# A change to a kernel

A Trainium2 kernel in raw Bass. Each change is traced through the code before it is run; then its result is given, and at the end why.

## The inputs

From the reference program:

~~~python
kernel_name = 'mk_gnn_ffn_d1_gnn_r16_01e7d6'
~~~

The reference program's inputs, by name, type and shape:

~~~text
x: float32 [625, 512]
src: int32 [10625]
dst: int32 [10625]
L0_gnn_eps: float32 []
L0_gnn_W1: float32 [512, 1024]
L0_gnn_b1: float32 [1024]
L0_gnn_g1: float32 [1024]
L0_gnn_be1: float32 [1024]
L0_gnn_W2: float32 [1024, 512]
L0_gnn_b2: float32 [512]
L0_gnn_g2: float32 [512]
L0_gnn_be2: float32 [512]
L0_ffn_Wr: float32 [512, 64]
L0_ffn_sWg: float32 [2, 512, 512]
L0_ffn_sWu: float32 [2, 512, 512]
L0_ffn_sWd: float32 [2, 512, 512]
L0_ffn_Wg: float32 [64, 512, 512]
L0_ffn_Wu: float32 [64, 512, 512]
L0_ffn_Wd: float32 [64, 512, 512]
~~~

## The kernel

This version passes the check below. Parts that the changes do not touch are left out, as marked.

~~~python
import concourse.bass as bass
from concourse import mybir
from contextlib import ExitStack
f32 = mybir.dt.float32
f32r = mybir.dt.float32r
bf16 = mybir.dt.bfloat16
i16 = mybir.dt.int16
i32 = mybir.dt.int32
u32 = mybir.dt.uint32
ALU = mybir.AluOpType
ACT = mybir.ActivationFunctionType
AX = mybir.AxisListType
def gnn_moe_kernel(nc, x_in, src_in, dst_in, eps_in, W1, b1, g1, be1, W2, b2, g2, be2,
                   Wr, sWg, sWu, sWd, Wg, Wu, Wd, out):
    N, D = x_in.shape
    NE = src_in.shape[0]
    H = W1.shape[1]
    E = Wg.shape[0]
    NS = sWg.shape[0]
    TOPK = 6
    EPS = 1e-5
    P = 125
    T = N // P
    C = NE // P
    assert N == T * P and NE == C * P and D == 512 and H == 2 * D and E == 64
    KD = D // 128
    KH = H // 128
    U = 11
    CP = -(-C // U) * U
    HALF = 314
    NP = 2 * HALF
    CAP = 88
    TILES = -(-N // CAP)
    ROWS = TILES * CAP
    DUMMY = N
    TAB = DUMMY + CAP
    MAXOV = 128
    NR = 9
    NSH = NS * T
    ITEM0 = 4 + 3 * NS
    ITEMS = ITEM0 + 3 * E
    ctx = ExitStack()
    with ctx:
        base = [-(-nc.sbuf_base // 64) * 64]
        def region(size):
            at = base[0]
            base[0] = at + -(-size // 64) * 64
            assert base[0] <= nc.sbuf_usable_end, base[0]
            return at
        class Region:
            def __init__(self, size):
                self.start, self.end = region(size), 0
                self.end = base[0]
                self.at = self.start
            def rewind(self):
                self.at = self.start
            def place(self, name, shape, dt):
                n = mybir.dt.size(dt)
                for s in shape[1:]:
                    n *= s
                t = nc.alloc_sbuf_tensor_at(name, shape, dt, offset=self.at)
                self.at += -(-n // 32) * 32
                assert self.at <= self.end, (name, self.at - self.end)
                return t
        rMisc = Region(11136)
        rX = Region(T * D * 4)
        rH0 = Region(T * D * 4)
        rAT = Region(T * N * 4)
        rHT = Region(2 * KD * NP * 4 + 64)
# ... lines 70 to 79 left out
        before = m("before", [P, P], bf16)
# ... lines 81 to 92 left out
        after = m("after", [C, 1], f32)
# ... lines 94 to 105 left out
        vtmp = m("vtmp", [128, T], f32)
        marks = m("marks", [1, T + 2], f32)
        bscale = m("bscale", [128, KH + KD], f32)
        bshift = m("bshift", [128, KH + KD], f32)
        ovrow = m("ovrow", [1, 2 * MAXOV + 1], i32)
        lidx = m("lidx", [CAP, 1], i32)
        gidx = [m(f"gidx{i}", [CAP, 1], i32) for i in range(2)]
        sidx = [m(f"sidx{i}", [CAP, 1], i32) for i in range(2)]
        wr_f = m("wr_f", [128, KD, E], f32)
        wr_hi = m("wr_hi", [128, KD, E], f32r)
        wr_lo = m("wr_lo", [128, KD, E], f32r)
        x_sb = rX.place("x_sb", [P, T, D], f32)
        h0 = rH0.place("h0", [P, T, D], f32)
        rH0.rewind()
# ... lines 120 to 147 left out
        ysb = [rWin.place(f"ysb{i}", [CAP, D], f32) for i in range(2)]
# ... lines 149 to 179 left out
        ocol = rOh.place("ocol", [128, 6], f32)
        idx_sb = rOh.place("idx_sb", [CAP, E], i32)
        gate_sb = rOh.place("gate_sb", [CAP, E], f32)
        lcol = rOh.place("lcol", [CAP, 2], f32)
        iota64 = rOh.place("iota64", [128, E], f32)
        rowoff = rOh.place("rowoff", [128, E], f32)
        rHT.rewind()
        src_i = rHT.place("src_i", [C, P], i32)
        dstf = rHT.place("dstf", [C, P], f32)
        srcf = rHT.place("srcf", [C, P], f32)
        zrows = rHT.place("zrows", [CAP, D], f32)
        dst_i = rHT.place("dst_i", [C, P], i32)
        ps = ctx.enter_context(nc.psum_tensor("ps", [128, 8, 512], f32))
        x_tab = nc.dram_tensor("x_tab", [TAB, D], f32, kind="Internal").ap()
        out_tab = nc.dram_tensor("out_tab", [TAB, D], f32, kind="Internal").ap()
        slots = nc.dram_tensor("slots", [E * ROWS, 2], f32, kind="Internal").ap()
        def sem(name):
            return ctx.enter_context(nc.semaphore(name))
        s_edges, s_x, s_vec, s_eps, s_wr = (sem(n) for n in
                                            ("edges_in", "x_in", "vectors_in", "eps_in", "router_in"))
        s_raw = [sem(f"raw_in{i}") for i in range(NR)]
        s_pre = sem("prefilled")
# ... lines 202 to 219 left out
        s_acc = sem("base_sum")
        s_hi, s_lo = sem("weights_hi"), sem("weights_lo")
        s_g, s_u, s_th, s_d, s_tx = (sem(n) for n in ("gate_product", "up_product", "h_T", "down_product", "x_T"))
        s_silu, s_mul, s_hhi, s_hlo, s_y = (sem(n) for n in ("silu_done", "h_done", "h_hi", "h_lo", "y_ready"))
        s_xg = [sem(f"x_gathered{i}") for i in range(2)]
        s_xhi, s_xlo = sem("x_hi"), sem("x_lo")
        s_col = sem("index_column")
        s_go = sem("indirect_let_through")
        s_tab, s_scat, s_lc, s_li, s_out = (sem(n) for n in (
            "out_tab_base", "y_added", "extra_slots_in", "extra_index", "out_done"))
        W1v = W1.rearrange("(k p) n -> p k n", p=128)
        W2v = W2.rearrange("(k p) n -> p k n", p=128)
        first = [W1v[:, :, 0:512], W1v[:, :, 512:1024], W2v[:, 0:KD, :], W2v[:, KD:KH, :]]
        for s in range(NS):
            first += [w[s].rearrange("(k p) n -> p k n", p=128) for w in (sWg, sWu, sWd)]
        experts = [w.rearrange("e (k p) n -> e p k n", p=128) for w in (Wg, Wu, Wd)]
        G_, U_, D_ = 1, 2, 0
        PAIRS = (E - 2) // 2
        SIX = 6
        ROUNDS = (E - 4) // SIX
        assert 3 * SIX % NR == 0 and SIX % 2 == 0 and ROUNDS * SIX == E - 4
        uses = [len([i for i in range(ITEMS) if i % NR == s]) for s in range(NR)]
        def item_of(r, j):
            return ITEM0 + 3 * j - 1 + r
        def slot_of(r, j):
            return item_of(r, j) % NR
        def count_of(r, j, i=None):
            first_round = 16 * (item_of(r, j) // NR + 1)
            return first_round if i is None else i * (16 * 3 * SIX // NR) + first_round
        block = ctx.enter_context(nc.Block())
        @block.sync
        def _(sp):
            sp.dma_start(dst_i[:], dst_in.rearrange("(c p) -> c p", p=P)).then_inc(s_edges, 16)
            sp.dma_start(src_i[:], src_in.rearrange("(c p) -> c p", p=P)).then_inc(s_edges, 16)
            sp.dma_start(x_sb[:], x_in.rearrange("(t p) d -> p t d", p=P)).then_inc(s_x, 16)
            for i in range(2):
                sp.dma_start(raw[i][:], first[i]).then_inc(s_raw[i], 16)
            sp.wait_ge(s_adj, T)
            for i in range(2, ITEM0):
                if i >= NR:
                    sp.wait_ge(s_lo, i - NR + 1)
                if i == 6:
                    sp.wait_ge(s_z, KH + KD)
                if i == 7:
                    sp.wait_ge(s_acc, 1)
                    sp.wait_ge(s_xtab, 16)
                if i == 8:
                    sp.wait_ge(s_dest, 1)
                sp.dma_start(raw[i % NR][:], first[i]).then_inc(s_raw[i % NR], 16)
            for r, i in ((0, ITEM0), (1, ITEM0 + 1)):
                sp.wait_ge(s_lo, i - NR + 1)
                sp.dma_start(raw[i % NR][:], experts[r][0]).then_inc(s_raw[i % NR], 16)
            def load_step(j, c):
                for r in range(3):
                    slot = slot_of(r, c)
                    sp.wait_ge(s_lo, item_of(r, j) - NR + 1)
                    sp.dma_start(raw[slot][:], experts[r][j if r < 2 else j - 1]).then_inc(s_raw[slot], 16)
            for j in range(1, 4):
                load_step(j, j)
            with sp.Fori(0, ROUNDS) as i:
                for c in range(4, 4 + SIX):
                    load_step(i * SIX + c, c)
            sp.wait_ge(s_lo, ITEMS - NR)
            sp.dma_start(raw[(ITEMS - 1) % NR][:], experts[2][E - 1]).then_inc(s_raw[(ITEMS - 1) % NR], 16)
            sp.wait_ge(s_ov, 1)
            total = sp.value_load(ovrow[0:1, 2 * MAXOV:2 * MAXOV + 1], min_val=0, max_val=MAXOV)
            with sp.If(total > 0):
                with sp.Fori(0, total) as o:
                    e = sp.value_load(ovrow[0:1, bass.ds(o, 1)], min_val=0, max_val=E - 1)
                    sp.wait_ge(s_lo, o * 3 + ITEMS)
                    for r in range(3):
                        sp.dma_start(raw[r][:], experts[r][e]).then_inc(s_raw[r], 16)
            sp.wait_ge(s_scat, total * 16 + 16 * E)
            sp.dma_start(out.rearrange("(a b) d -> a (b d)", b=5), out_tab[0:N, :].rearrange("(a b) d -> a (b d)", b=5)).then_inc(s_out, 16)
            sp.wait_ge(s_out, 16)
        @block.gpsimd
        def _(pool):
            g = nc.gpsimd
            g.iota(iota16[:], pattern=[[1, N]], base=0, channel_multiplier=0).then_inc(s_cst, 1)
            g.memset(ident[:], 0.0).then_inc(s_cst, 1)
            pool.wait_ge(s_cst, 2)
# ... lines 301 to 309 left out
            g.iota(lpre[:, :, 0], pattern=[[0, TILES], [1, CAP]], base=DUMMY, channel_multiplier=0,
                   **imp).then_inc(s_cst, 1)
            g.memset(zrows[:], 0.0).then_inc(s_cst, 1)
            pool.wait_ge(s_cst, 10)
            g.dma_start(slots.rearrange("(e r) v -> e (r v)", r=ROWS),
                        lpre[:].rearrange("e r v -> e (r v)")).then_inc(s_pre, 16)
            g.dma_start(x_tab[DUMMY:TAB, :], zrows[:]).then_inc(s_pre, 16)
            g.dma_start(out_tab[DUMMY:TAB, :], zrows[:]).then_inc(s_pre, 16)
            g.memset(before[:], 1.0).then_inc(s_cst, 1)
            pool.wait_ge(s_cst, 11)
            g.affine_select(out=before[:], in_=before[:], compare_op=ALU.is_gt, fill=0.0, base=0,
                            pattern=[[1, P]], channel_multiplier=-1).then_inc(s_cst, 1)
            g.memset(ones_b[:], 1.0).then_inc(s_cst, 1)
            pool.wait_ge(s_xn, T)
            g.dma_start(x_tab[0:N, :].rearrange("(t p) d -> p t d", p=P), xn[:]).then_inc(s_xtab, 16)
            pool.wait_ge(s_z, KH + KD)
            g.iota(iota64[:], pattern=[[1, E]], base=0, channel_multiplier=0, **imp).then_inc(s_cst, 1)
            g.iota(rowoff[:], pattern=[[ROWS, E]], base=0, channel_multiplier=0, **imp).then_inc(s_cst, 1)
            g.iota(pair[:, :, 0].rearrange("p (k t) -> p k t", t=T), pattern=[[0, TOPK], [P, T]], base=0,
                   channel_multiplier=1, **imp).then_inc(s_cst, 1)
            pool.wait_ge(s_dest, 1)
            pool.wait_ge(s_cst, 16)
            pool.wait_ge(s_pre, 48)
            for n in range(TOPK * T):
                g.indirect_dma_start(out=slots, out_offset=bass.IndirectOffsetOnAxis(ap=dest_i[:, n:n + 1].bitcast(u32), axis=0),
                                     in_=pair[:, n, :], in_offset=None).then_inc(s_sct, 16)
            pool.wait_ge(s_sct, 16 * TOPK * T)
            g.dma_start(ltile[:], slots.rearrange("(e r) v -> e r v", r=ROWS)[:, 0:CAP, :]).then_inc(s_lst, 16)
            pool.wait_ge(s_xtab, 16)
            pool.wait_ge(s_idx, 1)
            def gather(j, h, copies):
                g.tensor_copy(gidx[h][:], idx_sb[:, bass.ds(j, 1)]).then_inc(s_col, 1)
                pool.wait_ge(s_col, copies)
                pool.sem_inc(s_go, 1)
                g.indirect_dma_start(out=xg[h][:], out_offset=None, in_=x_tab,
                                     in_offset=bass.IndirectOffsetOnAxis(ap=gidx[h][:].bitcast(u32), axis=0)
                                     ).then_inc(s_xg[h], 16)
            def scatter(j, h, copies):
                g.tensor_copy(sidx[h][:], idx_sb[:, bass.ds(j, 1)]).then_inc(s_col, 1)
                pool.wait_ge(s_col, copies)
                pool.wait_ge(s_y, j + (NSH + 1))
                if not isinstance(j, int) or j >= 1:
                    pool.wait_ge(s_scat, j * 16)
                pool.sem_inc(s_go, 1)
                g.indirect_dma_start(out=out_tab, out_offset=bass.IndirectOffsetOnAxis(ap=sidx[h][:].bitcast(u32), axis=0),
                                     in_=ysb[h][:], in_offset=None, compute_op=ALU.add).then_inc(s_scat, 16)
            gather(0, 0, 1)
            gather(1, 1, 2)
            pool.wait_ge(s_y, NSH)
            g.dma_start(out_tab[0:N, :].rearrange("(t p) d -> p t d", p=P), x_sb[:]).then_inc(s_tab, 16)
            pool.wait_ge(s_tab, 16)
            pool.wait_ge(s_tx, 1)
            gather(2, 0, 3)
            pool.wait_ge(s_tx, 2)
            gather(3, 1, 4)
            pool.wait_ge(s_tx, 3)
            gather(4, 0, 5)
            scatter(0, 0, 6)
            with pool.Fori(0, (E - 6) // 2) as i:
                for h in range(2):
                    pool.wait_ge(s_tx, i * 2 + (h + 4))
                    gather(i * 2 + (5 + h), 1 - h, i * 4 + (7 + 2 * h))
                    scatter(i * 2 + (1 + h), 1 - h, i * 4 + (8 + 2 * h))
            pool.wait_ge(s_tx, E - 2)
            gather(E - 1, 1, 2 * E - 5)
            for j in range(E - 5, E):
                scatter(j, j % 2, E + j + 1)
            pool.wait_ge(s_scat, 16 * E)
            pool.wait_ge(s_ov, 1)
            total = pool.value_load(ovrow[0:1, 2 * MAXOV:2 * MAXOV + 1], min_val=0, max_val=MAXOV)
            with pool.If(total > 0):
                with pool.Fori(0, total) as o:
                    at = pool.value_load(ovrow[0:1, bass.ds(o + MAXOV, 1)], min_val=0, max_val=E * ROWS - CAP)
                    g.dma_start(lcol[:], slots[bass.ds(at, CAP), :]).then_inc(s_lc, 16)
                    pool.wait_ge(s_li, o + 1)
                    pool.sem_inc(s_go, 1)
                    g.indirect_dma_start(out=xg[0][:], out_offset=None, in_=x_tab,
                                         in_offset=bass.IndirectOffsetOnAxis(ap=lidx[:, 0:1].bitcast(u32), axis=0)
                                         ).then_inc(s_xg[0], 16)
                    pool.wait_ge(s_y, o + (NSH + E + 1))
                    pool.sem_inc(s_go, 1)
                    g.indirect_dma_start(out=out_tab, out_offset=bass.IndirectOffsetOnAxis(ap=lidx[:, 0:1].bitcast(u32), axis=0),
                                         in_=ysb[0][:], in_offset=None, compute_op=ALU.add).then_inc(s_scat, 16)
                    pool.wait_ge(s_scat, o * 16 + 16 * (E + 1))
        @block.scalar
        def _(act):
            sc = nc.scalar
            at = 0
            for v, k in ((b1, KH), (g1, KH), (be1, KH), (b2, KD), (g2, KD), (be2, KD)):
                act.dma_start(vrows[at:at + k, :], v.rearrange("(k p) -> k p", p=128)).then_inc(s_vec, 16)
# ... lines 400 to 404 left out
            def split_hi(slot, use, buf):
                act.wait_ge(s_raw[slot], use)
                sc.activation(wt_hi[buf][:], raw[slot][:], ACT.Copy).then_inc(s_hi, 1)
            def a_copy(b):
                act.wait_ge(s_adj, b + 1)
                if b == 0:
                    act.wait_ge(s_pre, 48)
                else:
                    act.wait_ge(s_aT, b)
                q = 2 * (b % 2)
                sc.activation(ablk[:, 0:4 * P], ps[0:P, q, 0:4 * P], ACT.Copy).then_inc(s_ac, 1)
                sc.activation(ablk[:, 4 * P:N], ps[0:P, q + 1, 0:P], ACT.Copy).then_inc(s_ac, 1)
            def at_copy(b):
                act.wait_ge(s_aT, b + 1)
                if b >= 2:
                    act.wait_ge(s_agg, b - 1)
                sc.activation(aT[b % 2][:, 0:4, :], ps[0:P, 4, 0:4 * P].rearrange("p (s n) -> p s n", s=4),
                              ACT.Copy).then_inc(s_atc, 1)
                sc.activation(aT[b % 2][:, 4, :], ps[0:P, 7, 0:P], ACT.Copy).then_inc(s_atc, 1)
            def agg_hi(b):
                act.wait_ge(s_agg, b + 1)
                sc.activation(hT_hi[:, :, b * P:(b + 1) * P],
                              ps[:, 5, 0:KD * P].rearrange("p (k n) -> p k n", k=KD), ACT.Copy).then_inc(s_hhiT, 1)
# ... lines 428 to 442 left out
            def z_copy(i, dst, bias):
                act.wait_ge(s_z, i + 1)
                q = 2 * (i % 2)
                sc.activation(dst.rearrange("p (h n) -> p h n", h=2), ps[:, q:q + 2, 0:HALF], ACT.Identity,
                              bias=vcols[:, bias:bias + 1]).then_inc(s_zc, 1)
# ... lines 448 to 493 left out
            def silu(J, h, m_):
                act.wait_ge(s_g, J + 1)
                if not isinstance(J, int) or J >= 2:
                    act.wait_ge(s_th, J - 1)
                sc.activation(hs[h][0:m_, :], ps[0:m_, 0, :], ACT.Silu).then_inc(s_silu, 1)
            def h_hi(J, m_):
                act.wait_ge(s_th, J + 1)
                if not isinstance(J, int) or J >= 1:
                    act.wait_ge(s_d, J)
                sc.activation(hTj_hi[:, :, 0:m_], ps[:, 3, 0:KD * m_].rearrange("p (k n) -> p k n", k=KD),
                              ACT.Copy).then_inc(s_hhi, 1)
# ... lines 505 to 521 left out
            def x_hi(j, h):
                act.wait_ge(s_tx, j + 1)
                if not isinstance(j, int) or j >= 2:
                    act.wait_ge(s_u, j + (NSH - 1))
                sc.activation(xT_hi[h][:], ps[:, 5, 0:KD * CAP].rearrange("p (k n) -> p k n", k=KD),
                              ACT.Copy).then_inc(s_xhi, 1)
            def y_copy(j, h, gate):
                act.wait_ge(s_d, j + (NSH + 1))
                if not isinstance(j, int) or j >= 2:
                    act.wait_ge(s_scat, j * 16 - 16)
                sc.activation(ysb[h][:], ps[0:CAP, 2, :], ACT.Copy, scale=gate).then_inc(s_y, 1)
            x_hi(0, 0)
            h_hi(NSH - 1, P)
            def step(j, c, i=None):
                J = j + NSH
                h = c % 2
                silu(J, h, CAP)
                if c > 0:
                    h_hi(J - 1, CAP)
                if c < E - 1:
                    x_hi(j + 1, 1 - h)
                    split_hi(slot_of(0, c + 1), count_of(0, c + 1, i), G_)
                    act.wait_ge(s_u, J + 1)
                    split_hi(slot_of(1, c + 1), count_of(1, c + 1, i), U_)
                    act.wait_ge(s_d, J)
                    split_hi(slot_of(2, c + 1), count_of(2, c + 1, i), D_)
                else:
                    act.wait_ge(s_d, J)
                    split_hi((ITEMS - 1) % NR, 16 * uses[(ITEMS - 1) % NR], D_)
                if c > 0:
                    y_copy(j - 1, 1 - h, gate_sb[:, bass.ds(j - 1, 1)])
            for j in range(3):
                step(j, j)
            with act.Fori(0, ROUNDS) as i:
                for c in range(3, 3 + SIX):
                    step(i * SIX + c, c, i)
            step(E - 1, E - 1)
            h_hi(NSH + E - 1, CAP)
            y_copy(E - 1, 1, gate_sb[:, E - 1:E])
            act.wait_ge(s_ov, 1)
            total = act.value_load(ovrow[0:1, 2 * MAXOV:2 * MAXOV + 1], min_val=0, max_val=MAXOV)
            with act.If(total > 0):
                with act.Fori(0, total) as o:
                    for r, buf in enumerate((G_, U_, D_)):
                        act.wait_ge(s_raw[r], o * 16 + 16 * (uses[r] + 1))
                        act.wait_ge(s_d, o + (NSH + E))
                        sc.activation(wt_hi[buf][:], raw[r][:], ACT.Copy).then_inc(s_hi, 1)
                    x_hi(o + E, 0)
                    silu(o + (NSH + E), 0, CAP)
                    h_hi(o + (NSH + E), CAP)
                    act.wait_ge(s_scat, o * 16 + 16 * E)
                    y_copy(o + E, 0, lcol[:, 1:2])
        @block.vector
        def _(dve):
            v = nc.vector
            n_v = [0]
            def link(ins):
                n_v[0] += 1
                ins.then_inc(s_v, 1)
                dve.wait_ge(s_v, n_v[0])
# ... lines 582 to 595 left out
            link(v.tensor_scalar(after[:], pidx[0:C, :], 1.0, None, ALU.add))
            v.tensor_scalar(bounds[:, 0:T], touch[:], fromend[:], None, ALU.mult).then_inc(s_bnd, 1)
            v.tensor_scalar(bounds[:, T:2 * T], touch[:], after[:], None, ALU.mult).then_inc(s_bnd, 1)
            dve.wait_ge(s_edgeT, 1)
            v.tensor_copy(dcol[:, 0:C], ps[0:P, 6, 0:C])
            link(v.tensor_copy(scol[:, 0:C], ps[0:P, 6, C:2 * C]))
            def sources(a, b):
                for c in range(a, b):
                    v.tensor_scalar(oh[:, c, :], iota16[0:P, :], scol[:, c:c + 1], None, ALU.is_equal).then_inc(s_oh, 1)
            FIRST = 2
            sources(0, 9)
            dve.wait_ge(s_bndT, 1)
            v.tensor_reduce(bmax[:], ps[0:2 * T, 7, 0:C], axis=AX.X, op=ALU.max).then_inc(s_bmx, 1)
            sources(9, FIRST * U)
            dve.wait_ge(s_bmxT, 1)
# ... lines 611 to 629 left out
            def more_sources(b):
                made = FIRST if b == 0 else dve.value_load(brow_i[0:1, 2 * T + b - 1:2 * T + b],
                                                           min_val=FIRST, max_val=CP // U)
                want = dve.value_load(brow_i[0:1, 2 * T + b:2 * T + b + 1], min_val=FIRST, max_val=CP // U)
                with dve.If(want > made):
                    with dve.Fori(0, want - made) as i:
                        for u in range(U):
                            c = nc.s_assert_within((i + made) * U + u, u, CP - U + u,
                                                   skip_runtime_bounds_check_because="groups made <= CP / U")
                            v.tensor_scalar(oh[:, bass.ds(c, 1), :].rearrange("p a n -> p (a n)"), iota16[0:P, :],
                                            scol[:, bass.ds(c, 1)], None, ALU.is_equal).then_inc(s_oh, 1)
            def windows(b):
                lo = dve.value_load(brow_i[0:1, b:b + 1], min_val=0, max_val=C - 1)
                n = dve.value_load(brow_i[0:1, T + b:T + b + 1], min_val=1, max_val=CP // U)
                if b >= 1:
                    dve.wait_ge(s_adj, b)
                with dve.Fori(0, n) as i:
                    c = nc.s_assert_within(lo + i * U, 0, CP - U,
                                           skip_runtime_bounds_check_because="lo + U n <= CP")
                    v.tensor_tensor(win[:, bass.ds(i * U, U), :],
                                    iota16[0:P, b * P:(b + 1) * P].unsqueeze(1).broadcast_to([P, U, P]),
                                    dcol[:, bass.ds(c, U)].unsqueeze(2).broadcast_to([P, U, P]),
                                    ALU.is_equal).then_inc(s_win, 1)
            def newton(n, m_):
                link(v.reciprocal(rstd[0:m_, 0:n], vroot[0:m_, 0:n]))
                link(v.tensor_tensor(vtmp[0:m_, 0:n], rstd[0:m_, 0:n], rstd[0:m_, 0:n], ALU.mult))
                link(v.tensor_tensor(vtmp[0:m_, 0:n], vtmp[0:m_, 0:n], veps[0:m_, 0:n], ALU.mult))
                link(v.tensor_scalar(vtmp[0:m_, 0:n], vtmp[0:m_, 0:n], -0.5, 1.5, ALU.mult, ALU.add))
                link(v.tensor_tensor(rstd[0:m_, 0:n], rstd[0:m_, 0:n], vtmp[0:m_, 0:n], ALU.mult))
            def layernorm(dst, src, roots, done):
# ... lines 660 to 664 left out
                link(v.memset(marks[:, T:T + 1], 0.0))
                v.tensor_scalar(veps[0:P, :], mv[0:P, :, 1], EPS, None, ALU.add).then_inc(s_var, 1)
                dve.wait_ge(s_root, roots)
                newton(T, P)
# ... lines 669 to 684 left out
            def at_diag(b):
                dve.wait_ge(s_atc, 2 * b + 2)
                sl = aT[b % 2][:, b, :]
                v.scalar_tensor_tensor(sl, ident[0:P, 0:P], eps1[:], sl, ALU.mult, ALU.add).then_inc(s_at, 1)
            def agg_lo(b):
                dve.wait_ge(s_hhiT, b + 1)
                v.tensor_tensor(hT_lo[:, :, b * P:(b + 1) * P],
                                ps[:, 5, 0:KD * P].rearrange("p (k n) -> p k n", k=KD),
                                hT_hi[:, :, b * P:(b + 1) * P].bitcast(f32), ALU.subtract).then_inc(s_hT, 1)
            def split_lo(slot, i, buf):
                dve.wait_ge(s_hi, i + 2)
                v.tensor_tensor(wt_lo[buf][:], raw[slot][:], wt_hi[buf][:].bitcast(f32),
                                ALU.subtract).then_inc(s_lo, 1)
            dve.wait_ge(s_pre, 48)
            v.memset(hT_hi[:, :, N:NP].bitcast(f32), 0.0)
            v.memset(hT_lo[:, :, N:NP].bitcast(f32), 0.0)
            for b in range(2, T):
                if b >= 3:
                    more_sources(b)
                    windows(b)
                at_diag(b - 2)
                if b >= 3:
                    agg_lo(b - 3)
            v.tensor_tensor(x_sb[:], x_sb[:], h0[:], ALU.add).then_inc(s_v, 1)
            n_v[0] += 1
            at_diag(T - 2)
# ... lines 711 to 717 left out
            def bn_stats_of(z, i):
                dve.wait_ge(s_zc, i + 1)
                v.bn_stats(st6[:, 0, :], z[:, 0:HALF])
                link(v.bn_stats(st6[:, 1, :], z[:, HALF:N]))
                link(v.bn_aggr(mv[:, 0, :], st6[:, 0:2, :].rearrange("p a b -> p (a b)")))
                v.tensor_scalar(veps[:, 0:1], mv[:, 0, 1:2], EPS, None, ALU.add).then_inc(s_var, 1)
            def bn_scale(i, gam, bet):
                dve.wait_ge(s_root, i + 2)
                newton(1, 128)
                link(v.tensor_tensor(bscale[:, i:i + 1], rstd[:, 0:1], vcols[:, gam:gam + 1], ALU.mult))
                link(v.tensor_tensor(vtmp[:, 0:1], mv[:, 0, 0:1], bscale[:, i:i + 1], ALU.mult))
                v.tensor_tensor(bshift[:, i:i + 1], vcols[:, bet:bet + 1], vtmp[:, 0:1], ALU.subtract).then_inc(s_sc, 1)
# ... lines 730 to 740 left out
            def x1_piece(d):
                q = 4 + 2 * (d % 2)
                dve.wait_ge(s_h2T, d + 1)
                v.tensor_tensor(x_sb[:, 0:4, d * 128:(d + 1) * 128], x_sb[:, 0:4, d * 128:(d + 1) * 128],
                                ps[0:P, q, :].rearrange("p (t n) -> p t n", t=4), ALU.add)
                v.tensor_tensor(x_sb[:, 4, d * 128:(d + 1) * 128], x_sb[:, 4, d * 128:(d + 1) * 128],
                                ps[0:P, q + 1, 0:128], ALU.add).then_inc(s_x1, 1)
            bn_stats_of(z2[:, 0, :], KH)
            for d in range(KD):
# ... lines 750 to 787 left out
            def route_mask():
                dve.wait_ge(s_cst, 16)
                link(v.tensor_tensor(ohk[:], iota64[0:P, :].unsqueeze(1).unsqueeze(1).broadcast_to([P, TOPK, T, E]),
                                     top8f[:, :, 0:TOPK].rearrange("p t k -> p k t").unsqueeze(3)
                                     .broadcast_to([P, TOPK, T, E]), ALU.is_equal))
                with nc.allow_low_precision(reason="sums of zeros and at most a single one"):
                    v.tensor_reduce(maskb[:], ohk[:].rearrange("p k t e -> p t e k"), axis=AX.X,
                                    op=ALU.add).then_inc(s_mask, 1)
            def route_dest():
                dve.wait_ge(s_pos, 1)
                link(v.tensor_tensor(slotv[:], ps[0:P, 6, 0:T * E].rearrange("p (t e) -> p t e", t=T),
                                     rowoff[0:P, :].unsqueeze(1).broadcast_to([P, T, E]), ALU.add))
                for k in range(TOPK):
                    v.tensor_tensor(prod[:, k, :, :], ohk[:, k, :, :], slotv[:], ALU.mult)
                link(v.memset(marks[:, T:T + 1], 0.0))
                link(v.tensor_reduce(dest[:], prod[:], axis=AX.X, op=ALU.add))
                v.tensor_copy(dest_i[:], dest[:].rearrange("p k t -> p (k t)")).then_inc(s_dest, 1)
# ... lines 805 to 820 left out
            def route_rows():
                dve.wait_ge(s_ovT, 1)
                v.tensor_copy(ovrow[:, 0:2 * MAXOV], ps[0:1, 4, 0:2 * MAXOV])
                link(v.tensor_copy(ovrow[:, 2 * MAXOV:2 * MAXOV + 1], incl[0:1, E - 1:E]))
                v.memset(marks[:, T + 1:T + 2], 0.0).then_inc(s_ov, 1)
            def route_index():
                dve.wait_ge(s_lstT, 1)
                link(v.tensor_copy(gate_sb[:], ps[0:CAP, 4, E:2 * E]))
                v.tensor_copy(idx_sb[:], ps[0:CAP, 4, 0:E]).then_inc(s_idx, 1)
            def mult(J, h, m_):
                dve.wait_ge(s_silu, J + 1)
                dve.wait_ge(s_u, J + 1)
                v.tensor_tensor(hs[h][0:m_, :], hs[h][0:m_, :], ps[0:m_, 1, :], ALU.mult).then_inc(s_mul, 1)
            def h_lo(J, m_):
                dve.wait_ge(s_hhi, J + 1)
                v.tensor_tensor(hTj_lo[:, :, 0:m_], ps[:, 3, 0:KD * m_].rearrange("p (k n) -> p k n", k=KD),
                                hTj_hi[:, :, 0:m_].bitcast(f32), ALU.subtract).then_inc(s_hlo, 1)
            def y_add(q):
                dve.wait_ge(s_d, q + 1)
                if q == 0:
                    dve.wait_ge(s_acc, 1)
                if q >= T:
                    dve.wait_ge(s_y, q - T + 1)
                v.tensor_tensor(x_sb[:, q % T, :], x_sb[:, q % T, :], ps[0:P, 2, :], ALU.add).then_inc(s_y, 1)
            plan = {0: route_top, 1: route_mask, 2: route_dest, 3: route_extra, 5: route_rows, 8: route_index}
            for q in range(NSH):
# ... lines 847 to 861 left out
            def x_lo(j, h):
                dve.wait_ge(s_xhi, j + 1)
                v.tensor_tensor(xT_lo[h][:], ps[:, 5, 0:KD * CAP].rearrange("p (k n) -> p k n", k=KD),
                                xT_hi[h][:].bitcast(f32), ALU.subtract).then_inc(s_xlo, 1)
# ... lines 866 to 869 left out
            def step(j, c):
                J = j + NSH
                h = c % 2
                if c > 0:
                    h_lo(J - 1, CAP)
                if c < E - 1:
                    x_lo(j + 1, 1 - h)
                    split_lo(slot_of(0, c + 1), item_of(0, j + 1), G_)
                    mult(J, h, CAP)
                    split_lo(slot_of(1, c + 1), item_of(1, j + 1), U_)
                    split_lo(slot_of(2, c + 1), item_of(2, j + 1), D_)
                else:
                    mult(J, h, CAP)
                    split_lo((ITEMS - 1) % NR, ITEMS - 1, D_)
# ... lines 884 to 888 left out
            step(E - 1, E - 1)
            h_lo(NSH + E - 1, CAP)
            total = dve.value_load(ovrow[0:1, 2 * MAXOV:2 * MAXOV + 1], min_val=0, max_val=MAXOV)
            with dve.If(total > 0):
                with dve.Fori(0, total) as o:
                    dve.wait_ge(s_lc, o * 16 + 16)
                    dve.wait_ge(s_scat, o * 16 + 16 * E)
                    v.tensor_copy(lidx[:], lcol[:, 0:1]).then_inc(s_li, 1)
                    for r, buf in enumerate((G_, U_, D_)):
                        split_lo(r, o * 3 + (ITEMS + r), buf)
                    x_lo(o + E, 0)
                    mult(o + (NSH + E), 0, CAP)
                    h_lo(o + (NSH + E), CAP)
        @block.tensor
        def _(pe):
            t_ = nc.tensor
            pe.wait_ge(s_cst, 3)
            pe.wait_ge(s_edgef, 2)
            t_.transpose(ps[0:P, 6, 0:C], dstf[:], ident[0:C, 0:C])
            t_.transpose(ps[0:P, 6, C:2 * C], srcf[:], ident[0:C, 0:C]).then_inc(s_edgeT, 1)
# ... lines 909 to 912 left out
            NV = 3 * (KH + KD)
# ... lines 914 to 943 left out
            def a_transpose(b):
                pe.wait_ge(s_ac, 2 * b + 2)
                if b >= 1:
                    pe.wait_ge(s_atc, 2 * b)
                for s in range(T):
                    o = ps[0:P, 4, s * P:(s + 1) * P] if s < 4 else ps[0:P, 7, 0:P]
                    last = t_.transpose(o, ablk[:, s * P:(s + 1) * P], ident[0:P, 0:P])
                last.then_inc(s_aT, 1)
            def aggregate(b):
                pe.wait_ge(s_at, b + 1)
                pe.wait_ge(s_h0, T)
                if b >= 1:
                    pe.wait_ge(s_hT, b)
                for d in range(KD):
                    for s in range(T):
                        last = t_.matmul(ps[:, 5, d * P:(d + 1) * P], h0[:, s, d * 128:(d + 1) * 128],
                                         aT[b % 2][:, s, :], start=(s == 0), stop=(s == T - 1))
                last.then_inc(s_agg, 1)
# ... lines 962 to 970 left out
            def split_product(outs, terms, relu=False):
                n = len(terms)
                for k, (ah, al, bh, bl) in enumerate(terms):
                    if relu:
                        pe.wait_ge(s_rlo, k + 1)
                        if k == KD:
                            pe.wait_ge(s_lo, 4)
                    for p_, (a, b) in enumerate(((ah, bh), (ah, bl), (al, bh))):
                        for o, r in zip(outs, b):
                            last = t_.matmul(o, a, r, start=(k == 0 and p_ == 0), stop=(k == n - 1 and p_ == 2))
                return last
            def halves(t, k):
                return [t[:, k, 0:HALF], t[:, k, HALF:NP]]
# ... lines 984 to 995 left out
            def h2_transpose(d):
                q = 4 + 2 * (d % 2)
                pe.wait_ge(s_r, KH + d + 1)
                if d >= 2:
                    pe.wait_ge(s_x1, d - 1)
                for t in range(T):
                    last = t_.transpose(ps[0:P, q + t // 4, (t % 4) * 128:(t % 4 + 1) * 128],
                                        z2[:, d, t * P:(t + 1) * P], ident[:])
                last.then_inc(s_h2T, 1)
# ... lines 1005 to 1038 left out
            def product(bank, m_, lhi, llo, buf, done):
                split_product([ps[0:m_, bank, :]],
                              [(lhi(k), llo(k), [wt_hi[buf][:, k, :]], [wt_lo[buf][:, k, :]])
                               for k in range(KD)]).then_inc(done, 1)
            def gate(J, m_, lhi, llo):
                if not isinstance(J, int) or J >= 1:
                    pe.wait_ge(s_silu, J)
                product(0, m_, lhi, llo, G_, s_g)
            def up(J, m_, lhi, llo):
                if not isinstance(J, int) or J >= 1:
                    pe.wait_ge(s_mul, J)
                product(1, m_, lhi, llo, U_, s_u)
            def h_transpose(J, h, m_):
                pe.wait_ge(s_mul, J + 1)
                if not isinstance(J, int) or J >= 1:
                    pe.wait_ge(s_hlo, J)
                for k in range(KD):
                    last = t_.transpose(ps[:, 3, k * m_:(k + 1) * m_], hs[h][0:m_, k * 128:(k + 1) * 128],
                                        ident[0:m_, 0:m_])
                last.then_inc(s_th, 1)
            def down(J, m_):
                pe.wait_ge(s_hlo, J + 1)
                if not isinstance(J, int) or J >= 1:
                    pe.wait_ge(s_y, J)
                product(2, m_, lambda k: hTj_hi[:, k, 0:m_], lambda k: hTj_lo[:, k, 0:m_], D_, s_d)
            def positions():
                pe.wait_ge(s_mask, 1)
                for t in range(T):
                    for s in range(t + 1):
                        last = t_.matmul(ps[0:P, 6, t * E:(t + 1) * E], before[:] if s == t else ones_b[:, 0:P],
                                         maskb[:, s, :], start=(s == 0), stop=(s == t))
                for s in range(T):
                    last = t_.matmul(ps[:, 7, 0:E], ones_b[:], maskb[:, s, :], start=(s == 0), stop=(s == T - 1))
                last.then_inc(s_pos, 1)
            def extra_rows():
                pe.wait_ge(s_ovc, 1)
                pe.wait_ge(s_exp, T)
                for r in range(2):
                    last = t_.transpose(ps[0:1, 4, r * MAXOV:(r + 1) * MAXOV], ocol[:, r:r + 1], ident[:])
                last.then_inc(s_ovT, 1)
            def list_columns():
                pe.wait_ge(s_lst, 16)
                pe.wait_ge(s_ov, 1)
                for r in range(2):
                    last = t_.transpose(ps[0:CAP, 4, r * E:(r + 1) * E], ltile[:, :, r], ident[0:E, 0:E])
                last.then_inc(s_lstT, 1)
            def x_transpose(j, h, use):
                pe.wait_ge(s_xg[h], use)
                if not isinstance(j, int) or j >= 1:
                    pe.wait_ge(s_xlo, j)
                for k in range(KD):
                    last = t_.transpose(ps[:, 5, k * CAP:(k + 1) * CAP], xg[h][:, k * 128:(k + 1) * 128],
                                        ident[0:CAP, 0:CAP])
                last.then_inc(s_tx, 1)
# ... lines 1093 to 1123 left out
            def step(j, h, hn, xuse, first_=False, last_=False):
                J = j + NSH
                i = item_of(0, j)
                if first_:
                    pe.wait_ge(s_lo, ITEM0 + 1)
                else:
                    pe.wait_ge(s_lo, i + 1)
                if first_:
                    pe.wait_ge(s_xlo, 1)
                else:
                    pe.wait_ge(s_xlo, j + 1)
                lhi = lambda k: xT_hi[h][:, k, :]
                llo = lambda k: xT_lo[h][:, k, :]
                gate(J, CAP, lhi, llo)
                if not first_:
                    h_transpose(J - 1, hn, CAP)
                if not last_:
                    x_transpose(j + 1, hn, xuse)
                if first_:
                    pe.wait_ge(s_lo, ITEM0 + 2)
                else:
                    pe.wait_ge(s_lo, i + 2)
                up(J, CAP, lhi, llo)
                if not first_:
                    pe.wait_ge(s_lo, i + 3)
                    down(J - 1, CAP)
# ... lines 1150 to 1169 left out
_INS = ['x', 'src', 'dst', 'L0_gnn_eps', 'L0_gnn_W1', 'L0_gnn_b1', 'L0_gnn_g1', 'L0_gnn_be1', 'L0_gnn_W2',
        'L0_gnn_b2', 'L0_gnn_g2', 'L0_gnn_be2', 'L0_ffn_Wr', 'L0_ffn_sWg', 'L0_ffn_sWu', 'L0_ffn_sWd',
        'L0_ffn_Wg', 'L0_ffn_Wu', 'L0_ffn_Wd']
def kernel(**inputs):
# ... lines 1174 to 1179 left out
    for name in _INS:
# ... lines 1181 to 1184 left out
        args.append(nc.dram_tensor(f"in_{name}", a.shape, _mybir.dt.from_np(a.dtype), kind="ExternalInput").ap())
    n, d = inputs['x'].shape
    args.append(nc.dram_tensor("out_0", (n, d), _mybir.dt.float32, kind="ExternalOutput").ap())
# ... lines 1188 to 1191 left out
~~~

## The check

Each version is built for the chip and then run in the instruction-level simulator with its race detector on. The run must end, and the outputs must be finite and agree with the reference within bounds. A version can fail by a data race, a semaphore race, a deadlock, NaN or inf, wrong values, a read of memory that it has not written, or a refusal by the build. The simulator fills memory that was never written with NaN and refuses most reads of bytes that still belong to an earlier tile.

## Change 1, to the kernel above

~~~diff
--- before.py
+++ after.py
@@ -37,6 +37,7 @@
     MAXOV = 128
     NR = 9
     NSH = NS * T
+    PRE = 6 * 16
     ITEM0 = 4 + 3 * NS
     ITEMS = ITEM0 + 3 * E
     ctx = ExitStack()
@@ -183,15 +184,18 @@
         lcol = rOh.place("lcol", [CAP, 2], f32)
         iota64 = rOh.place("iota64", [128, E], f32)
         rowoff = rOh.place("rowoff", [128, E], f32)
+        rH0.rewind()
+        rAT.rewind()
+        sums = [rH0.place("sum0", [P, T, D], f32), rAT.place("sum1", [P, T, D], f32)]
         rHT.rewind()
         src_i = rHT.place("src_i", [C, P], i32)
         dstf = rHT.place("dstf", [C, P], f32)
         srcf = rHT.place("srcf", [C, P], f32)
-        zrows = rHT.place("zrows", [CAP, D], f32)
+        zrows = rHT.place("zrows", [P, D], f32)
         dst_i = rHT.place("dst_i", [C, P], i32)
         ps = ctx.enter_context(nc.psum_tensor("ps", [128, 8, 512], f32))
         x_tab = nc.dram_tensor("x_tab", [TAB, D], f32, kind="Internal").ap()
-        out_tab = nc.dram_tensor("out_tab", [TAB, D], f32, kind="Internal").ap()
+        out_tab = [nc.dram_tensor(f"out_tab{i}", [TAB, D], f32, kind="Internal").ap() for i in range(2)]
         slots = nc.dram_tensor("slots", [E * ROWS, 2], f32, kind="Internal").ap()
         def sem(name):
             return ctx.enter_context(nc.semaphore(name))
@@ -225,8 +229,10 @@
         s_xhi, s_xlo = sem("x_hi"), sem("x_lo")
         s_col = sem("index_column")
         s_go = sem("indirect_let_through")
-        s_tab, s_scat, s_lc, s_li, s_out = (sem(n) for n in (
-            "out_tab_base", "y_added", "extra_slots_in", "extra_index", "out_done"))
+        s_scat = [sem(f"y_added{i}") for i in range(2)]
+        s_sum = [sem(f"sums_in{i}") for i in range(2)]
+        s_fin0, s_fin, s_lc, s_li, s_out = (sem(n) for n in (
+            "out_tile_half", "out_tile", "extra_slots_in", "extra_index", "out_done"))
         W1v = W1.rearrange("(k p) n -> p k n", p=128)
         W2v = W2.rearrange("(k p) n -> p k n", p=128)
         first = [W1v[:, :, 0:512], W1v[:, :, 512:1024], W2v[:, 0:KD, :], W2v[:, KD:KH, :]]
@@ -289,9 +295,15 @@
                     sp.wait_ge(s_lo, o * 3 + ITEMS)
                     for r in range(3):
                         sp.dma_start(raw[r][:], experts[r][e]).then_inc(s_raw[r], 16)
-            sp.wait_ge(s_scat, total * 16 + 16 * E)
-            sp.dma_start(out.rearrange("(a b) d -> a (b d)", b=5), out_tab[0:N, :].rearrange("(a b) d -> a (b d)", b=5)).then_inc(s_out, 16)
-            sp.wait_ge(s_out, 16)
+            sp.wait_ge(s_scat[0], total * 16 + 8 * E)
+            sp.wait_ge(s_y, total + (NSH + E))
+            sp.dma_start(sums[0][:], out_tab[0][0:N, :].rearrange("(t p) d -> p t d", p=P)).then_inc(s_sum[0], 16)
+            sp.wait_ge(s_scat[1], 8 * E)
+            sp.dma_start(sums[1][:], out_tab[1][0:N, :].rearrange("(t p) d -> p t d", p=P)).then_inc(s_sum[1], 16)
+            for t in range(T):
+                sp.wait_ge(s_fin, t + 1)
+                sp.dma_start(out[t * P:(t + 1) * P, :], x_sb[:, t, :]).then_inc(s_out, 16)
+            sp.wait_ge(s_out, 16 * T)
         @block.gpsimd
         def _(pool):
             g = nc.gpsimd
@@ -313,8 +325,11 @@
             pool.wait_ge(s_cst, 10)
             g.dma_start(slots.rearrange("(e r) v -> e (r v)", r=ROWS),
                         lpre[:].rearrange("e r v -> e (r v)")).then_inc(s_pre, 16)
-            g.dma_start(x_tab[DUMMY:TAB, :], zrows[:]).then_inc(s_pre, 16)
-            g.dma_start(out_tab[DUMMY:TAB, :], zrows[:]).then_inc(s_pre, 16)
+            g.dma_start(x_tab[DUMMY:TAB, :], zrows[0:CAP, :]).then_inc(s_pre, 16)
+            for tab in out_tab:
+                g.dma_start(tab[0:N, :].rearrange("(t p) d -> p t d", p=P),
+                            zrows[:].unsqueeze(1).broadcast_to([P, T, D])).then_inc(s_pre, 16)
+                g.dma_start(tab[DUMMY:TAB, :], zrows[0:CAP, :]).then_inc(s_pre, 16)
             g.memset(before[:], 1.0).then_inc(s_cst, 1)
             pool.wait_ge(s_cst, 11)
             g.affine_select(out=before[:], in_=before[:], compare_op=ALU.is_gt, fill=0.0, base=0,
@@ -329,7 +344,7 @@
                    channel_multiplier=1, **imp).then_inc(s_cst, 1)
             pool.wait_ge(s_dest, 1)
             pool.wait_ge(s_cst, 16)
-            pool.wait_ge(s_pre, 48)
+            pool.wait_ge(s_pre, PRE)
             for n in range(TOPK * T):
                 g.indirect_dma_start(out=slots, out_offset=bass.IndirectOffsetOnAxis(ap=dest_i[:, n:n + 1].bitcast(u32), axis=0),
                                      in_=pair[:, n, :], in_offset=None).then_inc(s_sct, 16)
@@ -344,37 +359,35 @@
                 g.indirect_dma_start(out=xg[h][:], out_offset=None, in_=x_tab,
                                      in_offset=bass.IndirectOffsetOnAxis(ap=gidx[h][:].bitcast(u32), axis=0)
                                      ).then_inc(s_xg[h], 16)
-            def scatter(j, h, copies):
+            def scatter(j, h, copies, before):
                 g.tensor_copy(sidx[h][:], idx_sb[:, bass.ds(j, 1)]).then_inc(s_col, 1)
                 pool.wait_ge(s_col, copies)
                 pool.wait_ge(s_y, j + (NSH + 1))
-                if not isinstance(j, int) or j >= 1:
-                    pool.wait_ge(s_scat, j * 16)
+                if not isinstance(before, int) or before >= 1:
+                    pool.wait_ge(s_scat[h], before * 16)
                 pool.sem_inc(s_go, 1)
-                g.indirect_dma_start(out=out_tab, out_offset=bass.IndirectOffsetOnAxis(ap=sidx[h][:].bitcast(u32), axis=0),
-                                     in_=ysb[h][:], in_offset=None, compute_op=ALU.add).then_inc(s_scat, 16)
+                g.indirect_dma_start(out=out_tab[h], out_offset=bass.IndirectOffsetOnAxis(ap=sidx[h][:].bitcast(u32), axis=0),
+                                     in_=ysb[h][:], in_offset=None, compute_op=ALU.add).then_inc(s_scat[h], 16)
             gather(0, 0, 1)
             gather(1, 1, 2)
-            pool.wait_ge(s_y, NSH)
-            g.dma_start(out_tab[0:N, :].rearrange("(t p) d -> p t d", p=P), x_sb[:]).then_inc(s_tab, 16)
-            pool.wait_ge(s_tab, 16)
             pool.wait_ge(s_tx, 1)
             gather(2, 0, 3)
             pool.wait_ge(s_tx, 2)
             gather(3, 1, 4)
             pool.wait_ge(s_tx, 3)
             gather(4, 0, 5)
-            scatter(0, 0, 6)
+            scatter(0, 0, 6, 0)
             with pool.Fori(0, (E - 6) // 2) as i:
                 for h in range(2):
                     pool.wait_ge(s_tx, i * 2 + (h + 4))
                     gather(i * 2 + (5 + h), 1 - h, i * 4 + (7 + 2 * h))
-                    scatter(i * 2 + (1 + h), 1 - h, i * 4 + (8 + 2 * h))
+                    scatter(i * 2 + (1 + h), 1 - h, i * 4 + (8 + 2 * h), i + h)
             pool.wait_ge(s_tx, E - 2)
             gather(E - 1, 1, 2 * E - 5)
             for j in range(E - 5, E):
-                scatter(j, j % 2, E + j + 1)
-            pool.wait_ge(s_scat, 16 * E)
+                scatter(j, j % 2, E + j + 1, j // 2)
+            pool.wait_ge(s_scat[0], 8 * E)
+            pool.wait_ge(s_scat[1], 8 * E)
             pool.wait_ge(s_ov, 1)
             total = pool.value_load(ovrow[0:1, 2 * MAXOV:2 * MAXOV + 1], min_val=0, max_val=MAXOV)
             with pool.If(total > 0):
@@ -388,9 +401,9 @@
                                          ).then_inc(s_xg[0], 16)
                     pool.wait_ge(s_y, o + (NSH + E + 1))
                     pool.sem_inc(s_go, 1)
-                    g.indirect_dma_start(out=out_tab, out_offset=bass.IndirectOffsetOnAxis(ap=lidx[:, 0:1].bitcast(u32), axis=0),
-                                         in_=ysb[0][:], in_offset=None, compute_op=ALU.add).then_inc(s_scat, 16)
-                    pool.wait_ge(s_scat, o * 16 + 16 * (E + 1))
+                    g.indirect_dma_start(out=out_tab[0], out_offset=bass.IndirectOffsetOnAxis(ap=lidx[:, 0:1].bitcast(u32), axis=0),
+                                         in_=ysb[0][:], in_offset=None, compute_op=ALU.add).then_inc(s_scat[0], 16)
+                    pool.wait_ge(s_scat[0], o * 16 + 8 * E + 16)
         @block.scalar
         def _(act):
             sc = nc.scalar
@@ -408,7 +421,7 @@
             def a_copy(b):
                 act.wait_ge(s_adj, b + 1)
                 if b == 0:
-                    act.wait_ge(s_pre, 48)
+                    act.wait_ge(s_pre, PRE)
                 else:
                     act.wait_ge(s_aT, b)
                 q = 2 * (b % 2)
@@ -525,10 +538,10 @@
                     act.wait_ge(s_u, j + (NSH - 1))
                 sc.activation(xT_hi[h][:], ps[:, 5, 0:KD * CAP].rearrange("p (k n) -> p k n", k=KD),
                               ACT.Copy).then_inc(s_xhi, 1)
-            def y_copy(j, h, gate):
+            def y_copy(j, h, gate, before):
                 act.wait_ge(s_d, j + (NSH + 1))
-                if not isinstance(j, int) or j >= 2:
-                    act.wait_ge(s_scat, j * 16 - 16)
+                if not isinstance(before, int) or before >= 1:
+                    act.wait_ge(s_scat[h], before * 16)
                 sc.activation(ysb[h][:], ps[0:CAP, 2, :], ACT.Copy, scale=gate).then_inc(s_y, 1)
             x_hi(0, 0)
             h_hi(NSH - 1, P)
@@ -549,7 +562,8 @@
                     act.wait_ge(s_d, J)
                     split_hi((ITEMS - 1) % NR, 16 * uses[(ITEMS - 1) % NR], D_)
                 if c > 0:
-                    y_copy(j - 1, 1 - h, gate_sb[:, bass.ds(j - 1, 1)])
+                    y_copy(j - 1, 1 - h, gate_sb[:, bass.ds(j - 1, 1)],
+                           (c - 1) // 2 if i is None else i * (SIX // 2) + (c - 1) // 2)
             for j in range(3):
                 step(j, j)
             with act.Fori(0, ROUNDS) as i:
@@ -557,7 +571,7 @@
                     step(i * SIX + c, c, i)
             step(E - 1, E - 1)
             h_hi(NSH + E - 1, CAP)
-            y_copy(E - 1, 1, gate_sb[:, E - 1:E])
+            y_copy(E - 1, 1, gate_sb[:, E - 1:E], (E - 1) // 2)
             act.wait_ge(s_ov, 1)
             total = act.value_load(ovrow[0:1, 2 * MAXOV:2 * MAXOV + 1], min_val=0, max_val=MAXOV)
             with act.If(total > 0):
@@ -569,8 +583,7 @@
                     x_hi(o + E, 0)
                     silu(o + (NSH + E), 0, CAP)
                     h_hi(o + (NSH + E), CAP)
-                    act.wait_ge(s_scat, o * 16 + 16 * E)
-                    y_copy(o + E, 0, lcol[:, 1:2])
+                    y_copy(o + E, 0, lcol[:, 1:2], o + E // 2)
         @block.vector
         def _(dve):
             v = nc.vector
@@ -695,7 +708,7 @@
                 dve.wait_ge(s_hi, i + 2)
                 v.tensor_tensor(wt_lo[buf][:], raw[slot][:], wt_hi[buf][:].bitcast(f32),
                                 ALU.subtract).then_inc(s_lo, 1)
-            dve.wait_ge(s_pre, 48)
+            dve.wait_ge(s_pre, PRE)
             v.memset(hT_hi[:, :, N:NP].bitcast(f32), 0.0)
             v.memset(hT_lo[:, :, N:NP].bitcast(f32), 0.0)
             for b in range(2, T):
@@ -892,13 +905,20 @@
             with dve.If(total > 0):
                 with dve.Fori(0, total) as o:
                     dve.wait_ge(s_lc, o * 16 + 16)
-                    dve.wait_ge(s_scat, o * 16 + 16 * E)
+                    dve.wait_ge(s_scat[0], o * 16 + 8 * E)
                     v.tensor_copy(lidx[:], lcol[:, 0:1]).then_inc(s_li, 1)
                     for r, buf in enumerate((G_, U_, D_)):
                         split_lo(r, o * 3 + (ITEMS + r), buf)
                     x_lo(o + E, 0)
                     mult(o + (NSH + E), 0, CAP)
                     h_lo(o + (NSH + E), CAP)
+            dve.wait_ge(s_sum[0], 16)
+            for t in range(T):
+                v.tensor_tensor(x_sb[:, t, :], x_sb[:, t, :], sums[0][:, t, :], ALU.add).then_inc(s_fin0, 1)
+            dve.wait_ge(s_sum[1], 16)
+            for t in range(T):
+                dve.wait_ge(s_fin0, t + 1)
+                v.tensor_tensor(x_sb[:, t, :], x_sb[:, t, :], sums[1][:, t, :], ALU.add).then_inc(s_fin, 1)
         @block.tensor
         def _(pe):
             t_ = nc.tensor
~~~

### Trace

1. The hunks in order.
 - `PRE = 6 * 16`: a new target for `s_pre`.
 - `sums[0]`, `sums[1]`: placed at the starts of rH0 and rAT. `zrows` grows from CAP to P partitions.
 - `out_tab` becomes two DRAM tables.
 - `s_scat` becomes two semaphores. New: `s_sum` (two), `s_fin0`, `s_fin`. `s_tab` goes.
 - SP tail: loads both tables into `sums`, then stores five tiles of `x_sb` to `out`.
 - Pool prefill: six DMAs on `s_pre`, two of them zero fills with a broadcast source.
 - Pool `scatter`: takes `before` and waits on `s_scat[h]`. The store of `x_sb` as table base goes.
 - Pool overflow loop: table 0 and `s_scat[0]`.
 - ACT: `a_copy` waits for PRE; `y_copy` takes `before`; the overflow wait moves into it.
 - DVE: waits for PRE; the overflow waits on `s_scat[0]`; two rounds of five adds at the end.

2. Prefill count. The DMAs are slots, x_tab dummy rows, then a row fill and a dummy fill for each of two tables: 1 + 1 + 4 = 6, so 96 = PRE. All four printed waits use 96 or stand behind one that does. `zrows` is still 2048 bytes a partition, so `dst_i` does not move, and `g.memset(zrows[:], 0.0)` covers all 125 partitions before `pool.wait_ge(s_cst, 10)`. The source broadcast [P, T, D] has step 0 on a source, and the Trainium skill's DMA page allows a source to repeat. The zero rows in rHT are overwritten by `hT_hi` only after `act.wait_ge(s_pre, PRE)` or `dve.wait_ge(s_pre, PRE)`. Closed.

3. Space. `sums` entries are 5*512*4 = 10240 bytes. rH0 is 10240, and rAT is 5*625*4 = 12500 rounded to 12544. Both fit and no region grows.

4. Who still uses rH0 and rAT when `sums` land? Some placements are left out (lines 120 to 147). SP first waits `s_scat[0] >= total*16 + 512` and `s_y >= total + NSH + E`. The last `y_copy` waits on the last `s_d`, and that down product waits on `s_hlo`, hence on all splits, products and transposes. Only scatter 63 may still run, reading `ysb[1]` (printed in rWin) and `sidx[1]` (misc). `sums[0]` in rH0 touches neither. `sums[1]` additionally waits `s_scat[1] >= 512`. Closed by these waits.

5. Does `x_sb` survive to the end? It is now read by the final adds. Nothing printed rewinds rX; the left-out placements cannot be checked. The last `y_add` is ordered before the new adds through `s_y`, SP and `dve.wait_ge(s_sum[0], 16)`. The second round waits `s_fin0 >= t + 1`, and each store waits `s_fin >= t + 1`. The five stores share `s_out`, but only the full 80 is awaited, so intermediate fills do not matter. Rows t*125 onward match `(t p)`. Values are base + table0 + table1. Closed.

6. The `before` counts of the scatters. Scatter 0: table 0, count 0. Loop i=0: j=1 table 1, count 0; j=2 table 0, count 1. Middle, i=14: j=29 table 1, earlier odd ones 14; j=30 table 0, earlier even ones 15, matches i+1. Last, i=28: j=57 count 28; j=58 count 29. Tail: 59//2 = 29 earlier odd ones (1..57), 60//2 = 30, 63//2 = 31. Adds into one table are therefore serial, as the Trainium skill's DMA page demands of accumulating DMAs to the same bytes. Different tables share no bytes.

7. `y_copy` counts. For expert j the count should be j//2. At c=3 in a round, j-1 = 6i+2 gives 3i+1 = i*3 + (3-1)//2. At c=8, j-1 = 6i+7 gives 3i+3 = i*3 + 7//2. The last is 63//2 = 31. In overflow, o + 32 on `s_scat[0]`. `ysb` is guarded.

8. Overflow. Scatter o waits `s_y` and the loop ends with `s_scat[0] >= 16*o + 528`, that is 33+o scatters. DVE rewrites `lidx` after `16*o + 512`. `lcol` is reloaded only after the previous scatter has landed. Closed.

9. The index buffers. `scatter` begins with `g.tensor_copy(sidx[h][:], idx_sb[...])`, and only later comes `pool.wait_ge(s_scat[h], before * 16)`. Which line says that scatter j-2, which takes its offsets from the same `sidx[h]`, has finished by that copy? In the old code scatter j-1 waited `s_scat >= (j-1)*16`, so scatters 0..j-2 had landed. In the new code scatter j-1 waits on the other semaphore and learns only of j-3 and earlier.

10. A concrete trip: scatter 0 issues with `sidx[0]`. Loop i=0, h=0: wait `s_tx >= 4`, gather 5, scatter 1 with `before` = 0, a wait on `s_scat[1] >= 0` that holds at once. h=1: wait `s_tx >= 5`, gather 6, then scatter 2 copies into `sidx[0]`. No Pool wait on `s_scat[0]` has occurred yet.

11. Is there an indirect edge? Scatter 1 waited `s_y >= NSH + 2`, so `y_copy(1)` is done; its own `before` is 0, so it waited for no scatter. `s_tx >= 5` means x_transpose(4), in PE step 3. It follows gate(NSH+3), which needs silu(NSH+2), and h_transpose(NSH+2), which needs mult(NSH+2). It needs `s_xlo >= 4`, hence x_hi(3) in ACT step 2. The down product before it, NSH+1 in PE step 2, needs `s_y >= NSH + 1`, i.e. `y_copy(0)`. The first `y_copy` that waits for scatter 0 is `y_copy(2)`, at the end of ACT step 3, and nothing above needs it. `s_xg[0]` shows gather 4 landed, not the scatter issued after it. No edge exists.

12. Does Pool program order serve instead? The Trainium skill's GPSIMD page says consecutive Pool instructions are no barrier between Q7 cores, and its DMA page makes the completion semaphore the only ordering for what a DMA touches. `gidx[h]` does not share the fault: its rewrite follows `s_tx`, which follows `s_xg[h]` of the previous use. Whether the detector ends the index read at issue or at completion is not shown by the printed lines; if at issue, this would go unreported.

13. The same shape recurs each trip: scatter 3 rewrites `sidx[1]` while only scatter 0 or older may be known complete. The tail j=59..63 repeats it.

14. Deadlock: scatter j needs y_copy(j), which needs scatter j-2; SP's final waits need only Pool and ACT. DVE's wait on `s_sum` comes after its last duties. No cycle.

15. Weighing: arithmetic, counts, space and prefill close. The one open fault is the rewrite of `sidx[h]` before scatter j-2 is known complete, met first at scatter 2 against scatter 0. It is an unordered write against the index read of an in-flight indirect DMA, so a data race is the forecast, with doubt left by how long the index read is held to last.

Verdict before the run: it fails with a data race (chance of passing: 39 in 100).

### Result

The version failed with a data race.

~~~text
RaceCondition: Single-core race (core 0)
WRITE(sidx0_89) without proper synchronization with prior op READ(sidx0_89) that updates y_added0 to 16, but this WRITE only waited on y_added0 >= 0.
Prior Instruction I-588 :  PL DMACopy out=[dt.float32@out_tab0_set:[[512, 713], [1, 512]]] in=[dt.float32@ysb0_118_set:[[512, 88], [1, 512]], dt.uint32@sidx0_89_set:[[1, 88], [1, 1]], R[Pool_last_index_586]] queue=qPoolDynamic mode=Copy oob_is_err=True cce_op=AluOpType.add single_packet=False ant_dge_precooked=False  update:S[y_added0]+=16
Current Instruction I-650 :  PL TensorCopy out=[dt.int32@sidx0_89_set:[[1, 88], [1, 1]]] in=[dt.int32@idx_sb_158_set:R[Pool_tmp_655][[64, 88], [1, 1]]]  update:S[index_column]++1
~~~

## Trying a fix

Steps 9 and 10 found it: I-588 is scatter 0, still reading `sidx0`; I-650 is scatter 2's `tensor_copy`, ordered only by `y_added0 >= 0`. The existing `before` wait, which demands 16 there, must precede the copy; moved once inside `scatter`, it covers both halves, loop and tail.

~~~diff
--- before.py
+++ after.py
@@ -361,9 +361,9 @@
                                      ).then_inc(s_xg[h], 16)
             def scatter(j, h, copies, before):
+                if not isinstance(before, int) or before >= 1:
+                    pool.wait_ge(s_scat[h], before * 16)
                 g.tensor_copy(sidx[h][:], idx_sb[:, bass.ds(j, 1)]).then_inc(s_col, 1)
                 pool.wait_ge(s_col, copies)
                 pool.wait_ge(s_y, j + (NSH + 1))
-                if not isinstance(before, int) or before >= 1:
-                    pool.wait_ge(s_scat[h], before * 16)
                 pool.sem_inc(s_go, 1)
                 g.indirect_dma_start(out=out_tab[h], out_offset=bass.IndirectOffsetOnAxis(ap=sidx[h][:].bitcast(u32), axis=0),
~~~

Before each rewrite of `sidx[h]`, all earlier scatters into that table have landed: scatter 2 waits for 16, scatter 63 for 496. The awaited scatters are already issued, so no cycle arises, and counts and space stay unchanged. The remaining risk is a second fault at the end, above all a left-out placement in rH0 or rAT beside `sums`, or `x_sb` reused. The printed waits appear to cover these, so a pass is more likely. Chance of passing: 80 in 100.

The patched version passed the check.

The run confirms that moving the wait clears the reported race, and the whole version then passes; the patched version was not run on a chip. The patch cures the fault: each rewrite of `sidx[h]` now follows the landing of its previous reader. It gives up only the overlap of that copy with the earlier scatter into the same table. The issue of the scatter already stood behind this wait, and both tables remain.

## Why change 1 failed

The deciding rule comes from the message: the indirect DMA's index read stays open until its completion semaphore arrives. Before the change, the shared `s_scat` chain protected the copy, because scatter j-1 waited there for all scatters through j-2.

Harm on a chip is unclear. The Trainium skill's DMA page makes the completion semaphore the ordering for DMAs. If only descriptor generation reads the indices, the intervening `s_col` waits, with each Q7 core in FIFO order, suggest that the read is over.

The trace in hindsight. Steps 9 to 11 decided it: the copy ahead of its wait, the trip from scatter 0 to scatter 2, and the search showing that no edge leads back through `s_tx` or `s_y`.

Step 2 is false in "All four printed waits": three printed waits use `PRE`, in the Pool stream, `a_copy` and the DVE stream. Step 14 is false in "SP's final waits need only Pool and ACT": SP also waits on `s_fin`, which DVE raises. Its conclusion stands, because SP issues both loads into `sums` before the first of those waits.

Step 12 left open whether the index read ends at issue or completion; the message settles that for the checker, at completion. Steps 4 and 5 rested partly on left-out placements; the patched version passed with them as they are. The recurrence in step 13 fits the code, but the failing run stopped at one pair, and the patched version orders every such pair with one wait inside `scatter`.

To carry over. When one completion semaphore is split in two, list every buffer whose reuse leaned on the shared chain, including the index tiles of indirect DMAs, and check that each rewrite is ordered, directly or indirectly, after the completion of its own previous reader.
